# A change to a kernel

A Trainium2 kernel in raw Bass. Each change is traced through the code before it is run; then its result is given, and at the end why.

## The kernel

This version passes the check below. Parts that the changes do not touch are left out, as marked.

~~~python
import concourse.bass as bass
from concourse import mybir
from contextlib import ExitStack
import numpy as np
B, C, IMG = 8, 192, 16
WIN = 8
L = WIN * WIN
NH, HD = 12, 16
P = 128
N = B * IMG * IMG
NT = N // P
CH = C // 2
PAIRS = CH // (2 * HD)
E, F = 6, 768
FT = F // P
NREL = (2 * WIN - 1) ** 2
CAP = N + P
PADROW = E * CAP
NBLK = (2 * N + E * (P - 1)) // P
ROW = C + 2
SKIP = 1 << 20
EP = 8
PART = 3
PLACE = (0, 2, 1)
REST = C - P
NCH = 2 * E
EARLY = [("rest", 0), ("down", 0), ("rest", 1), ("down", 1), ("rest", 2), ("down", 2), ("rest", 3), ("down", 3),
# ... lines 28 to 30 left out
NPART = 2 * E + NCH
HW_F = F // 2
APART = (3, 5, 7, 9, 11, 13)
RC = 512
NSTEP = L * L // RC
MS = RC // L
GM = 14
NGRP = -(-L // GM)
# ... lines 39 to 45 stand in the diff
                  ("relrow", 2)):
    _at[_name] = (_n, _n + _w)
    _n += _w
NCONST = _n
def constants():
# ... lines 51 to 55 left out
    put("ident", np.eye(P))
    put("before", p[:, None] < p[None, :])
    put("parity", (p[:, None] // HD) % 2 == np.arange(2)[None, :])
# ... lines 59 to 127 stand in the diff
        gw_m = [xg[:, 0, CH:CG], xg[:, 1, 0:EP]]
        wo_c = [[pT[0:CH, 2 * n + k, 0:CH + k] for k in range(2)] for n in range(2)]
        crdi = qT[0:L, 0, 0:L].bitcast(i32)
        crdf = qT[0:L, 0, L:2 * L]
        crdc = qT[0:L, 1, 0:L // 2].bitcast(bf16)
# ... lines 133 to 136 left out
        padrow = row[1][1]
        rowin = [row[n][0] for n in range(2)]
# ... lines 139 to 143 left out
        seen = sb("seen", [P, E], bf16)
        slot_p = sb("slot_p", [P, 2, E])
# ... lines 146 to 169 stand in the diff
            a, b = (up_ps[:, 0, :], up_ps[:, 1, :]) if t.last() else (bank7, bank[3])
            return a[:, 0:3 * P], b[:, 0:3 * P]
        def gathered(m):
            g = m // GM
            at = up_ps[:, g, :] if g < 4 else bank[2][:, :]
# ... lines 175 to 177 left out
        def bank_y(par):
            return bank[1 + 2 * par]
# ... lines 180 to 185 left out
        ident = cst[:, slice(*_at["ident"])]
        before = cst[:, slice(*_at["before"])]
# ... lines 188 to 195 left out
        s_raw1 = [sem("s_raw10"), sem("s_raw11")]
        s_raw2 = [sem("s_raw20"), sem("s_raw21")]
        s_set, s_rel, s_apart = sem("s_set"), sem("s_rel"), sem("s_apart")
        s_parts, s_rows = sem("s_parts"), sem("s_rows")
        s_cast, p_crd, p_bc, s_hot, p_gat, s_bias = (sem(n) for n in ("s_cast", "p_crd", "p_bc", "s_hot", "p_gat", "s_bias"))
        s_hi, s_lo = sem("s_hi"), sem("s_lo")
# ... lines 202 to 211 left out
        s_scat = [sem("s_scat0"), sem("s_scat1")]
        p_tot, v_tab, v_gate, a_gate, s_pad = (sem(n) for n in ("p_tot", "v_tab", "v_gate", "a_gate", "s_pad"))
        s_rowin = [sem("s_rowin0"), sem("s_rowin1")]
        p_bx, p_up, p_hT, p_dn = (sem(n) for n in ("p_bx", "p_up", "p_hT", "p_dn"))
        a_hi, a_gelu, a_ylow = (sem(n) for n in ("a_hi", "a_gelu", "a_ylow"))
# ... lines 217 to 222 stand in the diff
        s_out = sem("s_out")
        FIRST, LAST = -2, NT + 2
# ... lines 225 to 233 left out
            def after(self, k):
                return not self.fixed or self.n >= k
# ... lines 236 to 246 stand in the diff
        block = ctx.enter_context(nc.Block())
        @block.sync
        def _(sp):
            def load_x(t):
                if not t.there():
                    return
                if t.after(2):
                    sp.wait_ge(p_x, t.n - 1)
# ... lines 255 to 264 stand in the diff
                kind, m = EARLY[n]
                if m >= 2:
                    sp.wait_ge(s_lo, EARLY.index((kind, m - 2)) + 1)
                if kind == "rest":
# ... lines 269 to 290 left out
                load_early(n)
            load_x(Tile(0, 3))
# ... lines 293 to 299 stand in the diff
                    if isinstance(i, int) and i == 0:
                        sp.wait_ge(s_lo, EARLY.index(("down", 2)) + 1)
                    else:
                        sp.wait_ge(s_lo, NEARLY + 2 * i - 1)
                    load_down(DOWN0 + i, 0)
                if r == 1 and (not isinstance(i, int) or i < E):
                    if isinstance(i, int) and i == 0:
                        sp.wait_ge(s_lo, EARLY.index(("rest", 4)) + 1)
                    else:
                        sp.wait_ge(s_lo, NEARLY + 2 * i)
                    load_first(i)
            for s in range(0, 3):
# ... lines 312 to 318 stand in the diff
            with sp.Fori(LOOP_A, E - 1) as i:
                slot_(i, 0)
# ... lines 321 to 326 left out
            def load_rows(b, par):
                if not isinstance(b, int) or b >= 2:
                    sp.wait_ge(v_ring, b - 1)
                at = sp.value_load(off_i[0:1, bass.ds(b, 1)], min_val=0, max_val=PADROW)
                if isinstance(b, int) and b == 0:
# ... lines 332 to 346 stand in the diff
                sp.dma_start(back[:, 2 * b:2 * b + 2, :], made_v[b]).then_inc(s_back[b], 16)
            for b in range(B):
                sp.wait_ge(a_z, b + 1)
                sp.dma_start(out_v[b], oc[b]).then_inc(s_out, 16)
            sp.wait_ge(s_out, 16 * B)
        @block.gpsimd
        def _(pool):
            def rstd_of(t, ready, mv_, veps_, rstd_, g_v, g_r, eps):
                if not t.there():
                    return
                wait_apart(pool, ready, t.n + 1)
                pool.tensor_scalar(veps_[:, :], mv_[:, 1:2], eps, None, ALU.add).then_inc(g_v, 1)
# ... lines 359 to 369 stand in the diff
                                   w2s[:, bass.ds(c * (FT // 2), FT // 2), 0:C].bitcast(f32), ALU.subtract).then_inc(s_lo, 1)
            def early_lo(n):
                pool.wait_ge(s_hi, n + 1)
                kind, m = EARLY[n]
                if kind == "rest":
# ... lines 375 to 417 left out
            for s in range(NT, LAST + 1):
                slot_(s // 2, s % 2)
# ... lines 420 to 440 stand in the diff
            for k, a in enumerate((0, NREL - P)):
                act.dma_start(relraw[:, k, :], relT[a:a + P, :]).then_inc(s_const, 16)
# ... lines 443 to 491 left out
            def slot_(i, r):
# ... lines 493 to 512 left out
                    second_row(old)
                if now.fixed and now.n == 0:
# ... lines 515 to 522 stand in the diff
            def down_hi(c, par):
                act.activation(w2s[:, bass.ds(c * (FT // 2), FT // 2), 0:C], raw2[par][:, :, :], ACT.Copy).then_inc(s_hi, 1)
            def early_hi(n):
# ... lines 526 to 532 stand in the diff
            for n in range(2):
# ... lines 534 to 549 left out
            def gelu(b):
# ... lines 551 to 582 stand in the diff
            act.wait_ge(v_gate, 3)
            second_apart(APART[0])
            for b in range(B):
                if b + 1 < len(APART):
# ... lines 587 to 591 left out
        def _(dve):
            dve.memset(ones_f, 1.0)
            dve.memset(gw[:, :, E:EP], 0.0).then_inc(s_ones, 1)
            dve.memset(ones[:, :], 1.0)
# ... lines 596 to 602 stand in the diff
                    dve.memset(row[n][k][:, C:ROW], 0.0)
            dve.memset(gb[:, E:EP], NEG).then_inc(s_set, 1)
# ... lines 605 to 619 left out
            def rel_part(k):
                of = relrest[k - 2] if k >= 2 else relraw
# ... lines 622 to 628 left out
            for k in range(2):
                ins = dve.scalar_tensor_tensor(out=gw_m[k], in0=up_ps[0:CH, 3, 0:EP], scalar=-1.0 / C, in1=gw[:, k, :],
# ... lines 631 to 639 left out
            def bias_of(g):
                a, b = g * GM, min(L, (g + 1) * GM)
                at = up_ps[:, g, :] if g < 4 else bank[2][:, :]
# ... lines 643 to 815 left out
            def then(ins):
                step[0] += 1
                ins.then_inc(v_tab, 1)
                dve.wait_ge(v_tab, step[0])
            dve.wait_ge(s_table, 16)
            dve.wait_ge(p_tot, 1)
            dve.tensor_tensor(upto_f[:, :], bank[0][0:1, 0:E], region[0:1, :], ALU.subtract)
# ... lines 823 to 845 stand in the diff
            dve.wait_ge(v_gate, 1)
            dve.reciprocal(gates[:, 0, :], gtmp[:, :]).then_inc(v_gate, 1)
            dve.wait_ge(v_gate, 2)
            dve.tensor_tensor(gates[:, 1, :], gates[:, 1, :], gates[:, 0, :], ALU.mult).then_inc(v_gate, 1)
            dve.memset(xe[REST:REST + 2, :].bitcast(f32), 1.0)
            def x_parts(b, par):
                dve.wait_ge(p_bx, b + 1)
# ... lines 853 to 870 stand in the diff
                    dve.wait_ge(s_made[par], 16 * turn)
# ... lines 872 to 894 stand in the diff
                        dve.wait_ge(s_back[t // 2], 16)
# ... lines 896 to 911 left out
        def _(pe):
            def mm(o, a, b_, start=True, stop=True):
                return pe.matmul(o, a, b_, start=start, stop=stop)
# ... lines 915 to 958 left out
            def exponentials(t):
# ... lines 960 to 970 left out
                for x_ in range(NH // 2):
                    o = banks_pT(t)[x_ // 3][:, (x_ % 3) * P:(x_ % 3 + 1) * P]
                    at = 4 * (x_ % PAIRS) + 2 * (x_ // PAIRS)
# ... lines 974 to 985 left out
            def project(t, pieces=range(4)):
# ... lines 987 to 990 left out
                for piece in pieces:
                    w_sb, half = (wq, wk)[piece // 2], piece % 2
# ... lines 993 to 1098 left out
            for m in range(2):
                for k in range(2):
                    at = (2 * m + k) * P
# ... lines 1102 to 1119 left out
            def expert(b):
                return pe.value_load(exp_i[0:1, bass.ds(b, 1)], min_val=0, max_val=E - 1)
            def rows_in(b, par, done):
                pe.wait_ge(s_rowin[par], done)
                if not isinstance(b, int) or b >= 1:
                    pe.wait_ge(v_bx, b)
# ... lines 1126 to 1141 stand in the diff
                    pe.wait_ge(v_lo, 2 * b)
                for f in range(FT):
                    ins = pe.transpose(up_ps[:, 2 + f // 3, (f % 3) * P:(f % 3 + 1) * P], hid[:, f * P:(f + 1) * P], ident)
                ins.then_inc(p_hT, 1)
            def down(b, par, e):
                if not isinstance(b, int) or b >= 2:
                    pe.wait_ge(v_yrow, b - 1)
                at2 = e * (FT * 2 * C)
                w2f = w2s[:, :, :].rearrange("p a c -> p (a c)")
# ... lines 1151 to 1158 stand in the diff
            pe.wait_ge(s_lo, NPART)
            pe.wait_ge(s_rows, 16 * 2)
            e_now = expert(0)
# ... lines 1162 to 1181 stand in the diff
                parts = [z[t % 4]]
                if t not in APART:
                    pe.wait_ge(v_z, t + 1 - sum(u < t for u in APART))
# ... lines 1185 to 1195 left out
def kernel(x, L0_conv_Wq, L0_conv_Wk, L0_conv_Wv, L0_conv_Wo_w, L0_conv_Wo_b, L0_conv_rel_pos_bias,
# ... lines 1197 to 1199 left out
    c, table, places = constants()
# ... lines 1201 to 1213 left out
~~~

## The check

Each version is built for the chip and then run in the instruction-level simulator with its race detector on. The run must end, and the outputs must be finite and agree with the reference within bounds. A version can fail by a data race, a semaphore race, a deadlock, NaN or inf, wrong values, a read of memory that it has not written, or a refusal by the build. The simulator fills memory that was never written with NaN and refuses most reads of bytes that still belong to an earlier tile.

## Change 1, to the kernel above

~~~diff
--- before.py
+++ after.py
@@ -39,7 +39,12 @@
 NLOAD = 6
 CG = C // 2 + EP
 CW = C + EP
-TABLE = 11
+TABLE = 18
+SING, PAIR = 7, 15
+NUNIT = SING + PAIR
+PIECE = 3
+PW = F // PIECE
+WIDE = 2 * P
 _at = {}
 _n = 0
 for _name, _w in (("ident", P), ("before", P), ("parity", 2), ("experts", 2 * E), ("region", E),
@@ -59,69 +64,84 @@
     put("experts", np.tile(np.arange(E), 2)[None, :])
     put("region", (np.arange(E) * CAP)[None, :])
     put("relrow", np.stack([p, np.where(p >= 2 * P - NREL, p + NREL - P, -1)], 1))
-    table = np.concatenate([np.repeat(np.arange(NBLK), E), (np.arange(E)[None, :] <= np.arange(E)[:, None]).reshape(-1),
-                            np.arange(NBLK) * P]).astype(np.float32)[None, :]
+    unit = np.concatenate([np.arange(SING), np.arange(PAIR)])
+    table = np.concatenate([np.repeat(unit, E), (np.arange(E)[None, :] <= np.arange(E)[:, None]).reshape(-1),
+                            unit * np.repeat([P, WIDE], [SING, PAIR])]).astype(np.float32)[None, :]
     place = 2 * (p[:, None, None] + P * np.arange(NT)[None, :, None]) + np.arange(2)[None, None, :]
     places = np.concatenate([place.reshape(P, 2 * NT), np.full((P, 1), SKIP)], 1).astype(np.int32)
     return c, table, places
-def program(nc, x, wqT, wkT, wvT, woT, wo_b, relT, coords, gate_w, gate_b, w1, b1, w2, b2,
+def program(nc, x, wqT, wkT, wvT, woT, wo_b, relT, coords, gate_w, gate_b, w1_in, b1, w2_in, b2,
             const_d, table_d, place_d, out):
     f32, f32r, i32, u32 = mybir.dt.float32, mybir.dt.float32r, mybir.dt.int32, mybir.dt.uint32
     bf16 = mybir.dt.bfloat16
     ALU, ACT, AX = mybir.AluOpType, mybir.ActivationFunctionType, mybir.AxisListType
     NEG = -3.0e38
-    routed = nc.dram_tensor("routed", [PADROW + P, ROW], f32, kind="Internal").ap()
+    routed = nc.dram_tensor("routed", [PADROW + WIDE, ROW], f32, kind="Internal").ap()
     made = nc.dram_tensor("made", [2 * N, C], f32, kind="Internal").ap()
     with ExitStack() as ctx:
-        def sb(name, shape, dt=f32):
-            return ctx.enter_context(nc.sbuf_tensor(name, shape, dt))
+        def sb(name, shape, dt=f32, stage=ctx):
+            return stage.enter_context(nc.sbuf_tensor(name, shape, dt))
         def sem(name):
             return ctx.enter_context(nc.semaphore(name))
         cst = sb("cst", [P, NCONST])
         places = sb("places", [P, 2 * NT + 1], i32)
-        wq, wk, wv = (sb(n, [CH, 2, C]) for n in ("wq", "wk", "wv"))
-        wo = sb("wo", [CH + 1, 2, 2 * CG])
-        gw = sb("gw", [CH, 2, EP])
-        xg = sb("xg", [CH, 2, CG])
         gb, lg = sb("gb", [P, EP]), sb("lg", [P, EP])
-        w1h, w1m, w1l = (sb(n, [P, E, F], f32r) for n in ("w1h", "w1m", "w1l"))
-        w1e = sb("w1e", [REST + 2, E, F], f32r)
+        w1 = sb("w1all", [P, E, PIECE, 4, PW], f32r)
+        w1h, w1l, w1m = (w1[:, :, :, n, :] for n in range(3))
+        w1e = w1[0:REST + 2, :, :, 3, :]
         w2s = sb("w2s", [P, E * FT, 2 * C], f32r)
         b2all = sb("b2all", [P, E * C])
-        raw1 = [sb(f"raw1_{n}", [P, F]) for n in range(2)]
-        raw2 = [sb(f"raw2_{n}", [P, FT // 2, C]) for n in range(2)]
-        bias = sb("bias", [P, 2, NH, L], bf16)
-        eye = sb("eye", [P, P], bf16)
         ones = sb("ones", [P, P], bf16)
-        earlier = sb("earlier", [P, P], bf16)
         arena = sb("arena", [P, 4 * RC])
-        c_block = arena[0:1, 3 * RC:3 * RC + NBLK * E].rearrange("p (a b) -> p a b", a=NBLK)
-        c_upto = arena[0:1, 3 * RC + NBLK * E:3 * RC + NBLK * E + E * E].rearrange("p (a b) -> p a b", a=E)
-        c_row = arena[0:1, 3 * RC + (NBLK + E) * E:3 * RC + (NBLK + E) * E + NBLK]
-        c_all = arena[0:1, 3 * RC:3 * RC + (NBLK + E) * E + NBLK]
-        split = sb("split", [P, 4 * RC], f32r)
-        hTh = split[:, 0:F].rearrange("p (f t) -> p f t", f=FT)
-        hTl = split[:, F:2 * F].rearrange("p (f t) -> p f t", f=FT)
+        c_block = arena[0:1, 3 * RC:3 * RC + NUNIT * E].rearrange("p (a b) -> p a b", a=NUNIT)
+        c_upto = arena[0:1, 3 * RC + NUNIT * E:3 * RC + NUNIT * E + E * E].rearrange("p (a b) -> p a b", a=E)
+        c_row = arena[0:1, 3 * RC + (NUNIT + E) * E:3 * RC + (NUNIT + E) * E + NUNIT]
+        c_all = arena[0:1, 3 * RC:3 * RC + (NUNIT + E) * E + NUNIT]
         ytok = sb("ytok", [P, NT, 2 * CG])
-        b1raw = b2all[0:E, 0:F]
-        b1parts = [w1l[0:E, E - 1 - k, :] for k in range(2)]
-        xin = [sb("xin", [CH, 2, P]), arena[0:CH, RC:RC + 2 * P].rearrange("p (k n) -> p k n", k=2)]
-        xpad = sb("xpad", [P, ROW])
+        with ExitStack() as attention:
+            def early(name, shape, dt=f32):
+                return sb(name, shape, dt, attention)
+            wq, wk, wv = (early(n, [CH, 2, C]) for n in ("wq", "wk", "wv"))
+            wo = early("wo", [CH + 1, 2, 2 * CG])
+            gw = early("gw", [CH, 2, EP])
+            xg = early("xg", [CH, 2, CG])
+            raw1 = [early(f"raw1_{n}", [P, F]) for n in range(2)]
+            raw2 = [early(f"raw2_{n}", [P, FT // 2, C]) for n in range(2)]
+            bias = early("bias", [P, 2, NH, L], bf16)
+            eye = early("eye", [P, P], bf16)
+            earlier = early("earlier", [P, P], bf16)
+            xin0 = early("xin", [CH, 2, P])
+            xpad = early("xpad", [P, ROW])
+            xnT = early("xnT", [CH, 2, P])
+            qT = early("qT", [CH, 2, P])
+            kbd = early("kbd", [CH, 2, 2, 2, L])
+            vbd = [early(f"vbd{n}", [P, 2, NH // 2, 2, HD + 1]) for n in range(2)]
+            soft = early("soft", [P, 3 * NH * L])
+            oT = early("oT", [CH + 1, 2, P])
+            osb = early("osb", [P, C])
+        with ExitStack() as experts_stage:
+            def late(name, shape, dt=f32):
+                return sb(name, shape, dt, experts_stage)
+            fix = late("fix", [P, PIECE, 4, PW], f32r)
+            xh, xl, xm, xe = (late(n, [P, WIDE], f32r) for n in ("xh", "xl", "xm", "xe"))
+            hTh, hTl = (late(n, [P, FT, WIDE], f32r) for n in ("hTh", "hTl"))
+            wide = late("wide", [P, FT, WIDE])
+            ylow = [late(f"ylow{n}", [P, C]) for n in range(2)]
+        with ExitStack() as end:
+            z = [sb(f"z{n}", [P, C], f32, end) for n in range(4)]
+            apart = [sb(f"apart{n}", [P, C], f32, end) for n in range(len(APART))]
+            oc_more = [sb(f"oc{n}", [CH, 2, 2 * P], f32, end) for n in range(4)]
+        hid = wide[:, 0:3, :].rearrange("p a b -> p (a b)")
+        b1raw = b2all[0:E, 0:F].rearrange("e (q c) -> e q c", q=PIECE)
+        b1parts = [w1l[0:E, E - 1 - k, :, :] for k in range(2)]
+        xin = [xin0, arena[0:CH, RC:RC + 2 * P].rearrange("p (k n) -> p k n", k=2)]
         xn = xpad[:, 0:C]
-        xnT = sb("xnT", [CH, 2, P])
-        qT = sb("qT", [CH, 2, P])
-        kbd = sb("kbd", [CH, 2, 2, 2, L])
-        vbd = [sb(f"vbd{n}", [P, 2, NH // 2, 2, HD + 1]) for n in range(2)]
-        soft = sb("soft", [P, 3 * NH * L])
         prob = [soft[:, n * NH * L:(n + 1) * NH * L].rearrange("p (h m) -> p h m", h=NH) for n in range(2)]
         pT = soft[:, 2 * NH * L:3 * NH * L].rearrange("p (a b) -> p a b", a=NH // 2)
         hot = [ytok[:, 4:NT, :].rearrange("p a c -> p (a c)").bitcast(bf16)[:, 0:L * L].rearrange("p (m l) -> p m l", m=L),
                soft[:, :].bitcast(bf16)[:, 0:L * L].rearrange("p (m l) -> p m l", m=L)]
-        hid = pT[:, :, :].rearrange("p a b -> p (a b)")
-        oT = sb("oT", [CH + 1, 2, P])
         rmax = sb("rmax", [P, NH])
         inv = sb("inv", [P, NH])
-        osb = sb("osb", [P, C])
         relraw, *relrest = (osb[:, n * 2 * NH:(n + 1) * 2 * NH].rearrange("p (k h) -> p k h", k=2) for n in range(3))
         rel3 = osb[:, 6 * NH:9 * NH].bitcast(bf16).rearrange("p (k h t) -> p k h t", k=2, t=3)
         ones_f = xnT[0:CH, 0, 0:CH]
@@ -146,24 +166,23 @@
         slot = [sb(f"slot{n}", [P, 2], i32) for n in range(2)]
         gates = sb("gates", [P, 2, NT])
         gtmp = sb("gtmp", [P, NT])
-        tot_i, nb_i = (sb(n, [1, E], i32) for n in ("tot_i", "nb_i"))
-        tot_f, nb_f, last_f, upto_f, hop = (sb(n, [1, E]) for n in ("tot_f", "nb_f", "last_f", "upto_f", "hop"))
-        lead = sb("lead", [1, E + 1])
-        tri = arena[0:1, 0:E * E].rearrange("p (a b) -> p a b", a=E)
-        past, past_n = (arena[0:1, n * RC:n * RC + NBLK * E].rearrange("p (a b) -> p a b", a=NBLK) for n in (1, 2))
-        exp_f, base_f, off_f = (sb(n, [1, NBLK]) for n in ("exp_f", "base_f", "off_f"))
-        exp_i, off_i = (sb(n, [1, NBLK], i32) for n in ("exp_i", "off_i"))
-        xh, xl, xm, xe = (split[:, 2 * F + n * P:2 * F + (n + 1) * P] for n in range(4))
-        ylow = [prob[n][:, 6:9, :].rearrange("p a b -> p (a b)") for n in range(2)]
+        tot_i, nb_i, two_i = (sb(n, [1, E], i32) for n in ("tot_i", "nb_i", "two_i"))
+        tot_f, nb_f, two_f, upto_f, room, swap = (sb(n, [1, E]) for n in ("tot_f", "nb_f", "two_f", "upto_f", "room", "swap"))
+        upto_two = sb("upto_two", [1, E])
+        count_of, last_of, hop_of = ([sb(f"{n}{k}", [1, E]) for k in range(2)] for n in ("count_of", "last_of", "hop_of"))
+        lead_of = [sb(f"lead_of{k}", [1, E + 1]) for k in range(2)]
+        tri = [arena[0:1, k * E * E:(k + 1) * E * E].rearrange("p (a b) -> p a b", a=E) for k in range(3)]
+        past, past_n = (arena[0:1, n * RC:n * RC + NUNIT * E].rearrange("p (a b) -> p a b", a=NUNIT) for n in (1, 2))
+        exp_f, base_f, off_f = (sb(n, [1, NUNIT]) for n in ("exp_f", "base_f", "off_f"))
+        exp_i, off_i = (sb(n, [1, NUNIT], i32) for n in ("exp_i", "off_i"))
         ring = sb("ring", [P, NBLK], i32)
         dest = [sb(f"dest{n}", [P, 1], i32) for n in range(2)]
-        free = [arena[:, n * 4 * P:(n + 1) * 4 * P] for n in range(4)] + [bias[:, :, :, :].bitcast(f32).rearrange("p t a b -> p (t a b)"), hid, raw1[0], raw1[1]]
-        oc = [part[0:CH, 0:4 * P].rearrange("p (k n) -> p k n", k=2) for part in free]
+        free = [arena[:, n * 4 * P:(n + 1) * 4 * P] for n in range(4)]
+        oc = [part[0:CH, 0:4 * P].rearrange("p (k n) -> p k n", k=2) for part in free] + oc_more
         back = w2s[:, 0:NT, :].bitcast(f32)
-        apart = [raw2[n % 2].rearrange("p f c -> p (f c)")[:, n // 2 * C:(n // 2 + 1) * C] for n in range(6)]
-        z = [prob[n % 2][:, n // 2 * 3:n // 2 * 3 + 3, :].rearrange("p a b -> p (a b)") for n in range(4)]
         bank = [ctx.enter_context(nc.psum_tensor(f"bank{n}", [P, 512], f32)) for n in range(4)]
         up_ps = ctx.enter_context(nc.psum_tensor("up_ps", [P, 4, 512], f32))
+        up_flat = up_ps[:, 0:2, :].rearrange("p n c -> p (n c)")[:, 0:F]
         s_ps = up_ps[:, 0:3, 0:2 * P]
         bank7 = up_ps[:, 3, :]
         def banks_pT(t):
@@ -217,6 +236,8 @@
         v_lo, v_bxh, v_bx, v_ring, v_yrow = (sem(n) for n in ("v_lo", "v_bxh", "v_bx", "v_ring", "v_yrow"))
         s_b2, g_b2 = sem("s_b2"), sem("g_b2")
         s_made = [sem("s_made0"), sem("s_made1")]
+        s_fix = [sem(f"s_fix{n}") for n in range(PIECE)]
+        p_wup, a_wgelu, a_whi, v_wlo, p_wdn = (sem(n) for n in ("p_wup", "a_wgelu", "a_whi", "v_wlo", "p_wdn"))
         s_back = [sem(f"s_back{n}") for n in range(B)]
         s_table = sem("s_table")
         v_z1, v_z, p_z, a_z, a_apart, v_lone = (sem(n) for n in ("v_z1", "v_z", "p_z", "a_z", "a_apart", "v_lone"))
@@ -236,11 +257,15 @@
         def wait_apart(eng, semaphore, value):
             eng.wait_ge(semaphore, value)
             eng.sem_inc(s_apart, 1)
+        def pieces(ap):
+            return ap.rearrange("p (q c) -> p q c", q=PIECE)
+        def piece_of(part, e):
+            return part[:, bass.ds(e, 1), :, :].rearrange("p a q c -> p (a q) c")
         def windows(ap):
             return ap.rearrange("p (i w j) -> p w i j", i=WIN, w=2)
         def windowed(ap):
             return ap.rearrange("p (w i j) -> p w i j", w=2, i=WIN)
-        w2_v = w2.rearrange("e (k f p) n -> (e k) p f n", k=2, p=P)
+        w2_v = w2_in.rearrange("e (k f p) n -> (e k) p f n", k=2, p=P)
         x_v = x.rearrange("b (k p) h w -> b p k (h w)", p=CH)
         out_v = out.rearrange("b (k p) h w -> b p k (h w)", p=CH)
         made_v = made.rearrange("(b t p k) c -> b p t (k c)", b=B, p=P, k=2)
@@ -255,10 +280,10 @@
                 sp.dma_start(xin[t.par][:, :, :], x_v[bass.ds(t.pair, 1), :, :, t.par * P:(t.par + 1) * P]
                              .rearrange("b p k n -> (b p) k n")).then_inc(s_xin[t.par], 16)
             def load_first(e):
-                sp.dma_start(raw1[0][:, :], w1[bass.ds(e, 1), 0:P, :].rearrange("a p f -> (a p) f")).then_inc(s_raw1[0], 16)
+                sp.dma_start(raw1[0][:, :], w1_in[bass.ds(e, 1), 0:P, :].rearrange("a p f -> (a p) f")).then_inc(s_raw1[0], 16)
             def load_rest(e):
                 for n in range(2):
-                    sp.dma_start(raw1[e % 2][n * REST:(n + 1) * REST, :], w1[e, P:C, :]).then_inc(s_raw1[e % 2], 16)
+                    sp.dma_start(raw1[e % 2][n * REST:(n + 1) * REST, :], w1_in[e, P:C, :]).then_inc(s_raw1[e % 2], 16)
             def load_down(c, par):
                 sp.dma_start(raw2[par][:, :, :], w2_v[bass.ds(c, 1), :, :, :].rearrange("a p f n -> (a p) f n")).then_inc(s_raw2[par], 16)
             def load_early(n):
@@ -293,7 +318,8 @@
             sp.wait_ge(g_dst, 3)
             sp.dma_start(routed[0:PADROW, :].rearrange("(e r) c -> r e c", e=E)[0:P, :, :],
                          padrow[:, :].unsqueeze(1).to_broadcast([P, E, ROW])).then_inc(s_pad, 16)
-            sp.dma_start(routed[PADROW:PADROW + P, :], padrow[:, :]).then_inc(s_pad, 16)
+            sp.dma_start(routed[PADROW:PADROW + WIDE, :].rearrange("(e r) c -> r e c", e=2),
+                         padrow[:, :].unsqueeze(1).to_broadcast([P, 2, ROW])).then_inc(s_pad, 16)
             def slot_(i, r):
                 load_x(Tile(i, r + 4))
                 if r == 0 and (not isinstance(i, int) or DOWN0 + i < NCH):
@@ -312,7 +338,7 @@
                 slot_(s // 2, s % 2)
             sp.wait_ge(s_parts, 2)
             for k in range(2):
-                sp.dma_start(w1e[REST + k:REST + k + 1, :, :].bitcast(f32),
+                sp.dma_start(w1e[REST + k:REST + k + 1, :, :, :].bitcast(f32),
                              b1parts[k].bitcast(f32)).then_inc(s_rows, 16)
             for s in range(3, 2 * LOOP_A):
                 slot_(s // 2, s % 2)
@@ -332,15 +358,37 @@
                     for n in range(2):
                         sp.wait_ge(s_scat[n], 32 * (NT // 2))
                 sp.dma_start(rowin[par][:, :], routed[bass.ds(at, P), :]).then_inc(s_rowin[par], 16)
+            def load_weights(p):
+                e = sp.value_load(exp_i[0:1, bass.ds(p + SING, 1)], min_val=0, max_val=E - 1)
+                for q in range(PIECE):
+                    if not isinstance(p, int) or p >= 1:
+                        sp.wait_ge(p_wup, PIECE * p - (PIECE - 1 - q))
+                    sp.dma_start(fix[:, q, 0:3, :].rearrange("p s c -> p (s c)"),
+                                 w1[:, bass.ds(e, 1), q, 0:3, :].rearrange("p a s c -> p (a s c)")).then_inc(s_fix[q], 16)
+                    sp.dma_start(fix[0:REST + 2, q, 3, :],
+                                 w1e[:, bass.ds(e, 1), q, :].rearrange("p a c -> p (a c)")).then_inc(s_fix[q], 16)
+            def load_pair(p):
+                sp.wait_ge(v_ring, SING + 2 * p)
+                at = sp.value_load(off_i[0:1, bass.ds(p + SING, 1)], min_val=0, max_val=PADROW)
+                for n in range(2):
+                    sp.dma_start(rowin[n][:, :], routed[bass.ds(at + n * P, P), :]).then_inc(s_rowin[n], 16)
             sp.wait_ge(s_pad, 16 * 2)
             sp.wait_ge(v_tab, TABLE)
             load_rows(0, 0)
             load_rows(1, 1)
-            with sp.Fori(1, NBLK // 2) as i:
-                load_rows(2 * i, 0)
-                load_rows(2 * i + 1, 1)
-            if NBLK % 2:
-                load_rows(NBLK - 1, 0)
+            sp.wait_ge(s_lo, NPART)
+            sp.wait_ge(s_rows, 16 * 2)
+            load_weights(0)
+            for b in range(2, SING):
+                load_rows(b, b % 2)
+            load_pair(0)
+            load_pair(1)
+            load_weights(1)
+            load_pair(2)
+            with sp.Fori(2, PAIR - 1) as p:
+                load_weights(p)
+                load_pair(p + 1)
+            load_weights(PAIR - 1)
             for n in range(2):
                 sp.wait_ge(s_made[n], 16 * ((NBLK + 1 - n) // 2))
             for b in range(B):
@@ -359,11 +407,10 @@
                 pool.wait_ge(g_v, t.n + 1)
                 pool.tensor_tensor(rstd_[:, :], veps_[:, :], half_neg[:, :], ALU.pow).then_inc(g_r, 1)
             def first_lo(e):
-                pool.tensor_tensor(w1l[:, bass.ds(e, 1), :].rearrange("p a f -> p (a f)"), raw1[0][:, :],
-                                   w1h[:, bass.ds(e, 1), :].rearrange("p a f -> p (a f)").bitcast(f32),
+                pool.tensor_tensor(piece_of(w1l, e), pieces(raw1[0][:, :]), piece_of(w1h, e).bitcast(f32),
                                    ALU.subtract).then_inc(s_lo, 1)
             def rest_lo(e):
-                pool.tensor_tensor(w1e[0:REST, e, :], raw1[e % 2][0:REST, :], w1m[0:REST, e, :].bitcast(f32),
+                pool.tensor_tensor(w1e[0:REST, e, :, :], pieces(raw1[e % 2][0:REST, :]), w1m[0:REST, e, :, :].bitcast(f32),
                                    ALU.subtract).then_inc(s_lo, 1)
             def down_lo(c, par):
                 pool.tensor_tensor(w2s[:, bass.ds(c * (FT // 2), FT // 2), C:2 * C], raw2[par][:, :, :],
@@ -420,21 +467,23 @@
             bound = pool.to_reg(2 * N - 1)
             pool.wait_ge(v_tab, TABLE)
             pool.wait_ge(s_b2, 16)
-            def add_b2(b, par):
-                e = pool.value_load(exp_i[0:1, bass.ds(b, 1)], min_val=0, max_val=E - 1)
+            def add_b2(b, par, e):
                 pool.wait_ge(a_ylow, b + 1)
                 pool.tensor_tensor(ylow[par][:, :], ylow[par][:, :], b2all[:, bass.ds(e * C, C)], ALU.add).then_inc(g_b2, 1)
             def store_rows(b, par):
-                add_b2(b, par)
                 wait_apart(pool, v_yrow, b + 1)
                 pool.indirect_dma_start(
                     out=made[:, :], out_offset=bass.IndirectOffsetOnAxis(ap=dest[par][:, :], axis=0),
                     in_=yrow[par][:, 0:C], in_offset=None, bounds_check=bound, oob_is_err=False).then_inc(s_made[par], 16)
-            with pool.Fori(0, NBLK // 2) as i:
-                store_rows(2 * i, 0)
-                store_rows(2 * i + 1, 1)
-            if NBLK % 2:
-                store_rows(NBLK - 1, 0)
+            for b in range(SING):
+                add_b2(b, b % 2, pool.value_load(exp_i[0:1, b:b + 1], min_val=0, max_val=E - 1))
+                store_rows(b, b % 2)
+            with pool.Fori(0, PAIR) as p:
+                e_pair = pool.value_load(exp_i[0:1, bass.ds(p + SING, 1)], min_val=0, max_val=E - 1)
+                for n in range(2):
+                    add_b2(2 * p + SING + n, n, e_pair)
+                for n in range(2):
+                    store_rows(2 * p + SING + n, n)
         @block.scalar
         def _(act):
             act.dma_start(cst[:, :], const_d).then_inc(s_const, 16)
@@ -515,8 +564,7 @@
                     early_hi(9)
                 if r == 0 and (not isinstance(i, int) or 1 <= i <= E):
                     act.wait_ge(s_raw1[0], 16 * E + 16 * i)
-                    act.activation(w1h[:, bass.ds(i - 1, 1), :].rearrange("p a f -> p (a f)"), raw1[0][:, :],
-                                   ACT.Copy).then_inc(s_hi, 1)
+                    act.activation(piece_of(w1h, i - 1), pieces(raw1[0][:, :]), ACT.Copy).then_inc(s_hi, 1)
                 if r == 1 and (not isinstance(i, int) or 0 <= i and DOWN0 + i < NCH):
                     act.wait_ge(s_raw2[0], 16 * DOWN0 // 2 + 16 * (i + 1))
                     down_hi(DOWN0 + i, 0)
@@ -526,7 +574,7 @@
                 kind, m = EARLY[n]
                 if kind == "rest":
                     act.wait_ge(s_raw1[m % 2], 32 * (m // 2 + 1))
-                    act.activation(w1m[:, m, :], raw1[m % 2][:, :], ACT.Copy).then_inc(s_hi, 1)
+                    act.activation(w1m[:, m, :, :], pieces(raw1[m % 2][:, :]), ACT.Copy).then_inc(s_hi, 1)
                 else:
                     act.wait_ge(s_raw2[m % 2], 16 * (m // 2 + 1))
                     down_hi(m, m % 2)
@@ -551,32 +599,50 @@
                 act.wait_ge(p_up, b + 1)
                 if not isinstance(b, int) or b >= 1:
                     act.wait_ge(p_hT, b)
-                act.activation(hid.rearrange("p (n c) -> p n c", n=2), up_ps[:, 0:2, 0:HW_F], ACT.Gelu).then_inc(a_gelu, 1)
+                act.activation(hid, up_flat, ACT.Gelu).then_inc(a_gelu, 1)
             def hi(b):
                 act.wait_ge(p_hT, b + 1)
                 if not isinstance(b, int) or b >= 1:
                     act.wait_ge(p_dn, b)
                 for n in range(2):
-                    act.activation(hTh[:, 3 * n:3 * n + 3, :], up_ps[:, 2 + n, 0:3 * P].rearrange("p (a b) -> p a b", a=3),
+                    act.activation(hTh[:, 3 * n:3 * n + 3, 0:P], up_ps[:, 2 + n, 0:3 * P].rearrange("p (a b) -> p a b", a=3),
                                    ACT.Copy).then_inc(a_hi, 1)
             def ylow_(b, par):
                 act.wait_ge(p_dn, b + 1)
                 if not isinstance(b, int) or b >= 2:
                     act.wait_ge(v_yrow, b - 1)
                 act.activation(ylow[par][:, :], bank_y(par)[:, C:2 * C], ACT.Copy).then_inc(a_ylow, 1)
-            def blk(b, par):
+            def wide_gelu(p, q):
+                act.wait_ge(p_wup, PIECE * p + q + 1)
+                if not isinstance(p, int) or p >= 1:
+                    act.wait_ge(v_wlo, PIECE * p - (PIECE - 1 - q))
+                act.activation(wide[:, 2 * q:2 * q + 2, :], up_ps[:, q, :].rearrange("p (f t) -> p f t", f=2),
+                               ACT.Gelu).then_inc(a_wgelu, 1)
+            def wide_hi(p, q):
+                act.wait_ge(a_wgelu, PIECE * p + q + 1)
+                act.activation(hTh[:, 2 * q:2 * q + 2, :], wide[:, 2 * q:2 * q + 2, :], ACT.Copy).then_inc(a_whi, 1)
+            def wide_low(p):
+                act.wait_ge(p_wdn, p + 1)
+                for n in range(2):
+                    act.wait_ge(v_yrow, 2 * p + SING - 1 + n)
+                    act.activation(ylow[n][:, :], bank_y(n)[:, C:2 * C], ACT.Copy).then_inc(a_ylow, 1)
+            gelu(0)
+            for b in range(SING - 1):
                 hi(b)
-                if not isinstance(b, int) or b + 1 < NBLK:
-                    gelu(b + 1)
-                ylow_(b, par)
-            gelu(0)
-            blk(0, 0)
-            blk(1, 1)
-            with act.Fori(1, (NBLK - 1) // 2) as i:
-                blk(2 * i, 0)
-                blk(2 * i + 1, 1)
-            for b in range((NBLK - 1) // 2 * 2, NBLK):
-                blk(b, b % 2)
+                gelu(b + 1)
+                ylow_(b, b % 2)
+            hi(SING - 1)
+            for q in range(PIECE):
+                wide_gelu(0, q)
+            ylow_(SING - 1, (SING - 1) % 2)
+            for q in range(PIECE):
+                wide_hi(0, q)
+            with act.Fori(1, PAIR) as p:
+                wide_low(p - 1)
+                for q in range(PIECE):
+                    wide_gelu(p, q)
+                    wide_hi(p, q)
+            wide_low(PAIR - 1)
             def second_apart(t):
                 act.wait_ge(s_back[t // 2], 16)
                 act.activation(apart[APART.index(t)], back[:, t, C:2 * C], ACT.Copy, scale=gates[:, 1, t:t + 1]).then_inc(a_apart, 1)
@@ -596,7 +662,8 @@
             dve.memset(oT[CH:CH + 1, :, :], 1.0)
             dve.memset(half_neg[:, :], -0.5)
             dve.memset(bias[L:P, 1, :, :], 0.0)
-            dve.memset(lead[:, :], 0.0)
+            for k in range(2):
+                dve.memset(lead_of[k][:, :], 0.0)
             for n in range(2):
                 dve.memset(vbd[n][:, :, :, :, :], 0.0)
                 for k in range(2):
@@ -823,23 +890,50 @@
             then(dve.scalar_tensor_tensor(out=tot_f[:, :], in0=bank[0][0:1, 0:E], scalar=-1.0, in1=region[0:1, :],
                                           op0=ALU.add, op1=ALU.subtract))
             then(dve.tensor_copy(tot_i[:, :], tot_f[:, :]))
-            then(dve.tensor_scalar(nb_i[:, :], tot_i[:, :], 7, None, ALU.arith_shift_right))
-            then(dve.tensor_copy(nb_f[:, :], nb_i[:, :]))
-            nbb = nb_f[:, :].unsqueeze(1)
-            dve.tensor_tensor(tri[:, :, :], c_upto, nbb.to_broadcast([1, E, E]), ALU.mult)
-            dve.tensor_scalar(hop[:, :], nb_f[:, :], -float(P), float(CAP), ALU.mult, ALU.add)
-            then(dve.scalar_tensor_tensor(out=lead[:, 0:E], in0=nb_f[:, :], scalar=-float(P), in1=upto_f[:, :],
+            dve.tensor_scalar(nb_i[:, :], tot_i[:, :], 7, None, ALU.arith_shift_right)
+            then(dve.tensor_scalar(two_i[:, :], tot_i[:, :], 8, None, ALU.arith_shift_right))
+            dve.tensor_copy(nb_f[:, :], nb_i[:, :])
+            then(dve.tensor_copy(two_f[:, :], two_i[:, :]))
+            dve.scalar_tensor_tensor(out=lead_of[0][:, 0:E], in0=nb_f[:, :], scalar=-float(P), in1=upto_f[:, :],
+                                     op0=ALU.mult, op1=ALU.add)
+            then(dve.tensor_tensor(tri[2], c_upto, two_f[:, :].unsqueeze(1).to_broadcast([1, E, E]), ALU.mult))
+            then(dve.tensor_reduce(upto_two[:, :], tri[2], AX.X, ALU.add))
+            then(dve.tensor_tensor(room[:, :], two_f[:, :], upto_two[:, :], ALU.subtract))
+            then(dve.tensor_scalar(swap[:, :], room[:, :], upto_two[:, E - 1:E], -float(PAIR), ALU.add, ALU.add))
+            then(dve.scalar_tensor_tensor(out=room[:, :], in0=swap[:, :], scalar=0.0, in1=two_f[:, :], op0=ALU.max, op1=ALU.min))
+            then(dve.tensor_tensor(count_of[1][:, :], two_f[:, :], room[:, :], ALU.subtract))
+            then(dve.scalar_tensor_tensor(out=count_of[0][:, :], in0=count_of[1][:, :], scalar=-2.0, in1=nb_f[:, :],
                                           op0=ALU.mult, op1=ALU.add))
-            dve.tensor_reduce(last_f[:, :], tri[:, :, :], AX.X, ALU.add)
-            then(dve.tensor_tensor(hop[:, :], hop[:, :], lead[:, 0:E], ALU.subtract))
-            dve.tensor_tensor(past[:, :, :], c_block, last_f[:, :].unsqueeze(1).to_broadcast([1, NBLK, E]), ALU.is_ge)
-            then(dve.tensor_tensor(hop[:, :], hop[:, :], lead[:, 1:E + 1], ALU.add))
+            dve.scalar_tensor_tensor(out=lead_of[1][:, 0:E], in0=count_of[0][:, :], scalar=float(P), in1=lead_of[0][:, 0:E],
+                                     op0=ALU.mult, op1=ALU.add)
+            for k in range(2):
+                dve.tensor_tensor(tri[k], c_upto, count_of[k][:, :].unsqueeze(1).to_broadcast([1, E, E]), ALU.mult)
+            for k in range(2):
+                ins = dve.tensor_scalar(hop_of[k][:, :], count_of[k][:, :], -float((P, WIDE)[k]), float(CAP), ALU.mult, ALU.add)
+            then(ins)
+            for k in range(2):
+                dve.tensor_reduce(last_of[k][:, :], tri[k], AX.X, ALU.add)
+            for k in range(2):
+                ins = dve.tensor_tensor(hop_of[k][:, :], hop_of[k][:, :], lead_of[k][:, 0:E], ALU.subtract)
+            then(ins)
+            part = [slice(0, SING), slice(SING, NUNIT)]
+            for k, n in enumerate((SING, PAIR)):
+                dve.tensor_tensor(past[:, part[k], :], c_block[:, part[k], :],
+                                  last_of[k][:, :].unsqueeze(1).to_broadcast([1, n, E]), ALU.is_ge)
+            for k in range(2):
+                ins = dve.tensor_tensor(hop_of[k][:, :], hop_of[k][:, :], lead_of[k][:, 1:E + 1], ALU.add)
+            then(ins)
             dve.tensor_reduce(exp_f[:, :], past[:, :, :], AX.X, ALU.add)
-            then(dve.tensor_tensor(past_n[:, :, :], past[:, :, :], hop[:, :].unsqueeze(1).to_broadcast([1, NBLK, E]), ALU.mult))
+            for k, n in enumerate((SING, PAIR)):
+                ins = dve.tensor_tensor(past_n[:, part[k], :], past[:, part[k], :],
+                                        hop_of[k][:, :].unsqueeze(1).to_broadcast([1, n, E]), ALU.mult)
+            then(ins)
             dve.tensor_scalar(exp_i[:, :], exp_f[:, :], float(E - 1), None, ALU.min)
             then(dve.tensor_reduce(base_f[:, :], past_n[:, :, :], AX.X, ALU.add))
-            then(dve.scalar_tensor_tensor(out=off_f[:, :], in0=base_f[:, :], scalar=lead[:, 0:1], in1=c_row,
-                                          op0=ALU.add, op1=ALU.add))
+            for k in range(2):
+                ins = dve.scalar_tensor_tensor(out=off_f[:, part[k]], in0=base_f[:, part[k]], scalar=lead_of[k][:, 0:1],
+                                               in1=c_row[:, part[k]], op0=ALU.add, op1=ALU.add)
+            then(ins)
             then(dve.tensor_scalar(off_i[:, :], off_f[:, :], float(PADROW), None, ALU.min))
             dve.wait_ge(a_gate, 1)
             dve.tensor_scalar(gtmp[:, :], gates[:, 1, :], 1.0, None, ALU.add).then_inc(v_gate, 1)
@@ -853,18 +947,41 @@
                 if not isinstance(b, int) or b >= 1:
                     dve.wait_ge(p_up, b)
                 first, rest = bank[0][:, 0:P], bank[0][0:REST, P:2 * P]
-                dve.tensor_copy(xh, first)
+                dve.tensor_copy(xh[:, 0:P], first)
+                dve.tensor_copy(xe[0:REST, 0:P], rest)
+                dve.tensor_copy(xm[0:REST, 0:P], rest).then_inc(v_bxh, 1)
+                dve.tensor_copy(ring[:, bass.ds(b, 1)], rowin[par][:, C:C + 1].bitcast(i32)).then_inc(v_ring, 1)
+                dve.wait_ge(v_bxh, b + 1)
+                dve.tensor_tensor(xl[:, 0:P], first, xh[:, 0:P].bitcast(f32), ALU.subtract)
+                dve.tensor_tensor(xm[REST:P, 0:P], rest, xm[0:REST, 0:P].bitcast(f32), ALU.subtract).then_inc(v_bx, 1)
+            def wide_high(p):
+                dve.wait_ge(p_bx, p + SING + 1)
+                if isinstance(p, int) and p == 0:
+                    dve.wait_ge(p_up, SING)
+                else:
+                    dve.wait_ge(p_wup, PIECE * p)
+                first, rest = bank[0][:, 0:WIDE], bank[0][0:REST, WIDE:2 * WIDE]
+                dve.tensor_copy(xh[:, :], first)
                 dve.tensor_copy(xe[0:REST, :], rest)
                 dve.tensor_copy(xm[0:REST, :], rest).then_inc(v_bxh, 1)
-                dve.tensor_copy(ring[:, bass.ds(b, 1)], rowin[par][:, C:C + 1].bitcast(i32)).then_inc(v_ring, 1)
-                dve.wait_ge(v_bxh, b + 1)
-                dve.tensor_tensor(xl, first, xh.bitcast(f32), ALU.subtract)
+                for n in range(2):
+                    dve.tensor_copy(ring[:, bass.ds(2 * p + SING + n, 1)], rowin[n][:, C:C + 1].bitcast(i32)).then_inc(v_ring, 1)
+            def wide_rest(p):
+                first, rest = bank[0][:, 0:WIDE], bank[0][0:REST, WIDE:2 * WIDE]
+                dve.wait_ge(v_bxh, p + SING + 1)
+                dve.tensor_tensor(xl[:, :], first, xh[:, :].bitcast(f32), ALU.subtract)
                 dve.tensor_tensor(xm[REST:P, :], rest, xm[0:REST, :].bitcast(f32), ALU.subtract).then_inc(v_bx, 1)
+            def wide_lo(p, q):
+                dve.wait_ge(a_whi, PIECE * p + q + 1)
+                if not isinstance(p, int) or p >= 1:
+                    dve.wait_ge(p_wdn, p)
+                dve.tensor_tensor(hTl[:, 2 * q:2 * q + 2, :], wide[:, 2 * q:2 * q + 2, :],
+                                  hTh[:, 2 * q:2 * q + 2, :].bitcast(f32), ALU.subtract).then_inc(v_wlo, 1)
             def lo(b):
                 for n in range(2):
                     dve.wait_ge(a_hi, 2 * b + n + 1)
-                    dve.tensor_tensor(hTl[:, 3 * n:3 * n + 3, :], up_ps[:, 2 + n, 0:3 * P].rearrange("p (a b) -> p a b", a=3),
-                                      hTh[:, 3 * n:3 * n + 3, :].bitcast(f32), ALU.subtract).then_inc(v_lo, 1)
+                    dve.tensor_tensor(hTl[:, 3 * n:3 * n + 3, 0:P], up_ps[:, 2 + n, 0:3 * P].rearrange("p (a b) -> p a b", a=3),
+                                      hTh[:, 3 * n:3 * n + 3, 0:P].bitcast(f32), ALU.subtract).then_inc(v_lo, 1)
             def y_out(b, par, turn):
                 dve.wait_ge(g_b2, b + 1)
                 if not isinstance(b, int) or b >= 2:
@@ -872,23 +989,36 @@
                 dve.wait_ge(v_ring, b + 1)
                 dve.tensor_copy(dest[par][:, :], ring[:, bass.ds(b, 1)])
                 dve.tensor_tensor(yrow[par][:, 0:C], bank_y(par)[:, 0:C], ylow[par][:, :], ALU.add).then_inc(v_yrow, 1)
+            def wide_out(p):
+                for n in range(2):
+                    y_out(2 * p + SING + n, n, p + (SING + 1 - n) // 2)
             x_parts(0, 0)
             x_parts(1, 1)
-            def blk(b, par, turn):
+            for b in range(SING):
                 lo(b)
-                if not isinstance(b, int) or b + 2 < NBLK:
-                    x_parts(b + 2, par)
-                if not isinstance(b, int) or b >= 1:
-                    y_out(b - 1, 1 - par, turn)
-            blk(0, 0, 0)
-            blk(1, 1, 0)
-            blk(2, 0, 0)
-            with dve.Fori(1, (NBLK - 3) // 2) as i:
-                blk(2 * i + 1, 1, i)
-                blk(2 * i + 2, 0, i)
-            for b in range((NBLK - 3) // 2 * 2 + 1, NBLK):
-                blk(b, b % 2, (b - 1) // 2)
-            y_out(NBLK - 1, (NBLK - 1) % 2, (NBLK - 1) // 2)
+                if b + 2 < SING:
+                    x_parts(b + 2, b % 2)
+                else:
+                    wide_high(b + 2 - SING)
+                    wide_rest(b + 2 - SING)
+                if b >= 1:
+                    y_out(b - 1, 1 - b % 2, (b - 1) // 2)
+            y_out(SING - 1, (SING - 1) % 2, (SING - 1) // 2)
+            for q in range(PIECE):
+                wide_lo(0, q)
+            def wide_blk(p, more):
+                wide_out(p - 1)
+                for q in range(PIECE - 1):
+                    wide_lo(p, q)
+                if more:
+                    wide_high(p + 1)
+                wide_lo(p, PIECE - 1)
+                if more:
+                    wide_rest(p + 1)
+            with dve.Fori(1, PAIR - 1) as p:
+                wide_blk(p, True)
+            wide_blk(PAIR - 1, False)
+            wide_out(PAIR - 1)
             def gated(t, k):
                 if k == 0:
                     if t % 2 == 0:
@@ -1126,16 +1256,52 @@
                 pe.transpose(bank[0][:, 0:P], rowin[par][:, 0:P], ident)
                 ins = pe.transpose(bank[0][0:REST, P:2 * P], rowin[par][:, P:C], ident)
                 ins.then_inc(p_bx, 1)
+            products = [(xh, 0, P), (xl, 0, P), (xh, 1, P), (xm, 2, P), (xe, 3, REST + 2)]
             def up(b, e):
                 pe.wait_ge(v_bx, b + 1)
                 if not isinstance(b, int) or b >= 1:
                     pe.wait_ge(a_gelu, b)
-                products = [(xh, w1h, P), (xl, w1h, P), (xh, w1l, P), (xm, w1m, P), (xe, w1e, REST + 2)]
+                for q in range(PIECE):
+                    for k, (part, of, rows) in enumerate(products):
+                        w_e = w1[0:rows].rearrange("p a q s c -> p (a q s c)")[:, bass.ds((e * PIECE + q) * 4 * PW + of * PW, PW)]
+                        ins = mm(up_ps[:, q // 2, q % 2 * PW:(q % 2 + 1) * PW], part[0:rows, 0:P], w_e, start=k == 0,
+                                 stop=k == len(products) - 1)
+                ins.then_inc(p_up, 1)
+            def wide_up(p):
+                pe.wait_ge(v_bx, p + SING + 1)
+                for q in range(PIECE):
+                    pe.wait_ge(s_fix[q], 32 * p + 32)
+                    if not isinstance(p, int) or p >= 1:
+                        pe.wait_ge(a_wgelu, PIECE * p - (PIECE - 1 - q))
+                    elif q == 2:
+                        pe.wait_ge(v_lo, 2 * SING)
+                    for f in range(2):
+                        for k, (part, of, rows) in enumerate(products):
+                            ins = mm(up_ps[:, q, f * WIDE:(f + 1) * WIDE], fix[0:rows, q, of, f * P:(f + 1) * P],
+                                     part[0:rows, :], start=k == 0, stop=k == len(products) - 1)
+                    ins.then_inc(p_wup, 1)
+            def wide_rows(p):
                 for n in range(2):
-                    for k, (part, w_sb, rows) in enumerate(products):
-                        w_e = w_sb[0:rows, :, :].rearrange("p a f -> p (a f)")[:, bass.ds(e * F + n * HW_F, HW_F)]
-                        ins = mm(up_ps[:, n, 0:HW_F], part[0:rows, :], w_e, start=k == 0, stop=k == len(products) - 1)
-                ins.then_inc(p_up, 1)
+                    pe.wait_ge(s_rowin[n], 16 * p + 16 * ((SING + 1 - n) // 2 + 1))
+                pe.wait_ge(v_bx, p + SING)
+                for n in range(2):
+                    pe.transpose(bank[0][:, n * P:(n + 1) * P], rowin[n][:, 0:P], ident)
+                    ins = pe.transpose(bank[0][0:REST, WIDE + n * P:WIDE + (n + 1) * P], rowin[n][:, P:C], ident)
+                ins.then_inc(p_bx, 1)
+            def wide_down(p):
+                e = pe.value_load(exp_i[0:1, bass.ds(p + SING, 1)], min_val=0, max_val=E - 1)
+                w2f = w2s[:, :, :].rearrange("p a c -> p (a c)")
+                pe.wait_ge(v_yrow, 2 * p + SING)
+                for f in range(FT):
+                    if f % 2 == 0:
+                        pe.wait_ge(v_wlo, PIECE * p + f // 2 + 1)
+                    at = e * (FT * 2 * C) + f * 2 * C
+                    for n in range(2):
+                        mm(bank_y(n)[:, 0:2 * C], hTh[:, f, n * P:(n + 1) * P], w2f[:, bass.ds(at, 2 * C)], start=f == 0,
+                           stop=False)
+                        ins = mm(bank_y(n)[:, 0:C], hTl[:, f, n * P:(n + 1) * P], w2f[:, bass.ds(at, C)], start=False,
+                                 stop=f == FT - 1)
+                ins.then_inc(p_wdn, 1)
             def hidT(b):
                 pe.wait_ge(a_gelu, b + 1)
                 if not isinstance(b, int) or b >= 1:
@@ -1151,8 +1317,8 @@
                 for f in range(FT):
                     if f % 3 == 0:
                         pe.wait_ge(v_lo, 2 * b + f // 3 + 1)
-                    mm(bank_y(par)[:, 0:2 * C], hTh[:, f, :], w2f[:, bass.ds(at2 + f * 2 * C, 2 * C)], start=f == 0, stop=False)
-                    ins = mm(bank_y(par)[:, 0:C], hTl[:, f, :], w2f[:, bass.ds(at2 + f * 2 * C, C)], start=False,
+                    mm(bank_y(par)[:, 0:2 * C], hTh[:, f, 0:P], w2f[:, bass.ds(at2 + f * 2 * C, 2 * C)], start=f == 0, stop=False)
+                    ins = mm(bank_y(par)[:, 0:C], hTl[:, f, 0:P], w2f[:, bass.ds(at2 + f * 2 * C, C)], start=False,
                              stop=f == FT - 1)
                 ins.then_inc(p_dn, 1)
             pe.wait_ge(v_tab, TABLE)
@@ -1162,20 +1328,24 @@
             rows_in(0, 0, 16)
             up(0, e_now)
             rows_in(1, 1, 16)
-            def blk(b, par, nxt, done):
+            for b in range(SING):
                 hidT(b)
-                if nxt >= 1:
+                if b + 1 < SING:
                     up(b + 1, expert(b + 1))
-                if nxt >= 2:
-                    rows_in(b + 2, par, done)
-                down(b, par, expert(b))
-            blk(0, 0, 2, 32)
-            blk(1, 1, 2, 32)
-            with pe.Fori(1, (NBLK - 2) // 2) as i:
-                blk(2 * i, 0, 2, 16 * i + 32)
-                blk(2 * i + 1, 1, 2, 16 * i + 32)
-            for b in range((NBLK - 2) // 2 * 2, NBLK):
-                blk(b, b % 2, min(2, NBLK - 1 - b), 16 * (b // 2) + 32)
+                else:
+                    wide_up(0)
+                if b + 2 < SING:
+                    rows_in(b + 2, b % 2, 16 * (b // 2) + 32)
+                else:
+                    wide_rows(b + 2 - SING)
+                down(b, b % 2, expert(b))
+            with pe.Fori(0, PAIR - 2) as p:
+                wide_down(p)
+                wide_up(p + 1)
+                wide_rows(p + 2)
+            wide_down(PAIR - 2)
+            wide_up(PAIR - 1)
+            wide_down(PAIR - 1)
             for t in range(NT):
                 if t % 2 == 0 and t >= 4:
                     pe.wait_ge(a_z, t // 2 - 1)
~~~

### Trace

1. The hunks in order.
- Constants: TABLE 11→18; SING 7, PAIR 15, NUNIT 22; PIECE 3, PW 256, WIDE 256. The host table has 22 units.
- `routed` grows to PADROW+256 rows. `sb` gains `stage`, and w1h/w1l/w1m/w1e become parts of `w1all`.
- The stages `attention`, `experts_stage` and `end` are opened and closed one after another. `rmax`, `inv`, `ring`, `exp_i` and others are still made by plain `sb` after them.
- New semaphores are s_fix, p_wup, a_wgelu, a_whi, v_wlo and p_wdn.
- Sync: `load_weights`, `load_pair`, and a wider padding store. Pool: `add_b2` takes e, and there is a pair loop.
- Scalar: wide_gelu, wide_hi, wide_low. Vector: the table arithmetic and wide_*. Tensor: `up` in three pieces, wide_up, wide_rows, wide_down.

2. Unit count. NBLK = (4096 + 6·127)//128 = 4858//128 = 37, and 7 + 2·15 = 37. At most 16 full pairs can occur; with 16, at most 5 odd blocks remain, so moving one pair out gives 7 singles. The split fits.

3. TABLE. The `then` calls are tot_f, tot_i, two_i, two_f, tri[2], upto_two, room, swap, room, count1, count0, hop, hop, hop, past_n, base_f, off_f, off_i. That is 18, equal to TABLE. `count_of[0]` signals before `lead_of[1]` reads it. Closed.

4. Row loading. `load_pair(p)` waits `v_ring >= 7+2p`: 7 for p=0, 9 for p=1, 35 for p=14. `wide_rows(0)` waits s_rowin0 at 16·(4+1)=80, after four singles and one pair, and s_rowin1 at 64, after three singles and one pair. At p=14 the values are 304 and 288, equal to 19 and 18 loads. Each wait demands the whole count so far. Closed.

5. Is there a cycle at the changeover? In the Tensor loop, b=5 does hidT(5), up(6), wide_rows(0), down(5). Vector b=4 has given x_parts(6), so v_bx reaches 7. Vector b=5 runs wide_high(0) after p_bx 8 and p_up 7, both produced. Tensor b=6 runs wide_up(0); q=2 waits v_lo 14, given by lo(6), which precedes wide_high(1). The latter waits p_wup 3 and p_bx 9, both reachable. Sync load_weights(1) waits p_wup 1, 2, 3. A middle trip, p=7, waits p_wup 19, 20, 21. The last, p=14, waits 40, 41, 42. No cycle.

6. PSUM. Wide piece q uses bank q of up_ps. Its two 256-column groups run one after the other, so the second `start` clears only bits of a finished group, as the Trainium skill's page "PSUM — Partial Sum Buffer" describes. Narrow up puts q=0,1 in bank 0 and q=2 in bank 1, and `up_flat` reads 768 contiguous floats. wide_down writes bank 1 and bank 3 after v_yrow 2p+7, so the readers are finished. Closed.

7. hid lies on wide[:, 0:3]. wide_gelu(0,0) waits p_wup 1, behind hidT(6) in Tensor order, and matmuls complete in program order. hTh is rewritten by wide_hi(0) only after ylow_(6) has waited p_dn 7. Closed.

8. Which addresses do the stages use? `attention` holds wq, wk, wv (1536 B each), wo 1664, gw 64, xg 832, raw1 6144, raw2 4608, bias 3072, eye and earlier 512, xin 1024, xpad 776, xnT, qT and oT 1024 each, kbd 2048, vbd 3264, soft 9216, osb 768: 41672 B. `experts_stage` holds fix 12288, x parts 4096, hTh/hTl 12288, wide 6144, ylow 1536: 36352 B. `end` holds 3072+4608+8192 = 15872 B.
Permanent ones before them: w1all 73728, w2s 55296, b2all 4608, ones 256, arena 8192, ytok 13312, so 155392 B plus cst, places, gb and lg. Kept apart, all of these are over 249000 B, above the roughly 212992 B usable. Closing each stage must therefore release its bytes, and the build fits only with the stages overlaid.

9. Are the handovers between stages ordered? load_weights(0) overwrites wq.. and raw1 after v_tab 18, s_lo NPART and s_rows. `end` buffers are written after s_back, which follows s_made for all 37 stores. These overlays are plausible.

10. What do the tensors allocated after the three `with` blocks receive? `rmax = sb("rmax", [P, NH])` and `inv = sb("inv", [P, NH])` are printed after `end` has closed, with `stage=ctx`. A tensor is deallocated on leaving its context, so the next allocation starts from the freed space, which is where wq began. Nothing printed reserves the 41672 B maximum of the stages. The statistics, `half_neg`, `row`, `slot`, `gates`, `lead_of`, `exp_i`, `off_i` and `ring` share this path where their `sb` calls follow it. `lead_of`, `gates`, `exp_i`, `off_i` and `ring` visibly do.

11. Does any wait order them against the attention tensors? At the start Vector runs `dve.memset(lead_of[k][:, :], 0.0)` and other memsets with only signals to their own consumers. The freed space holds the weight tensors, filled by DMAs at the start. Those loads are left out, but no printed wait stands between them and these memsets. In the attention loop, rmax and inv take 96 B from the head of the space, inside wq, while `project` reads wq on Tensor. Before this change rmax and wq had separate bytes, so no old wait was needed to order that pair.

12. Later the same bytes are `fix`. Sync's `load_weights` writes 12288 B there while exp_i, off_i and ring are being read and written by Sync, Pool, Tensor and Vector. For p >= 1, the `ring` copy by Vector and the fix DMA of the same pair p have no wait between them. Wrong experts and offsets would follow, but later than the collisions of step 11.

13. Weighing. The pair protocol, table count, banks and waits all hold. The unclosed place is the reuse of freed stage space by permanent tensors. Its first effect is unordered access between start-up DMAs or Tensor reads of the weights and Vector writes of small tensors, which the race detector meets before outputs are compared. Wrong values rank second, should those accesses happen to be ordered. The forecast is a data race.

Verdict before the run: it fails with a data race (chance of passing: 32 in 100).

### Result

The version was refused by the build.

~~~text
ValueError: only gpsimd can initiate dmas that cast (dtypes that differ, or float32r to float32r), but attempted to cast in_=AP(tensor=SBTensorHandle(name='w1all', shape=VecI64([128, 6, 3, 4, 256]), dtype=dt.float32r, base_partition=0, manual_sbuf_range=None, manual_base_name=None, donated_from=None), offset=RuntimeValue(val=BinaryOp(left=RuntimeValue(val=RegisterHandle(name="SP_tmp_load_exp_i_208", engine=SP), min_val=0, max_val=5, guaranteed_mod_val=0, out_of_modulus=1), right=RuntimeValue(val=3072, min_val=3072, max_val=3072, guaranteed_mod_val=0, out_of_modulus=3072), op=mult), min_val=0, max_val=15360, guaranteed_mod_val=0, out_of_modulus=3072), ap=[[18432, 128], [1, 768]], const_val=None, runtime_checks=(), dep_tracking_offset=None) to out=AP(tensor=SBTensorHandle(name='fix', shape=VecI64([128, 3, 4, 256]), dtype=dt.float32r, base_partition=0, manual_sbuf_range=None, manual_base_na
  line 1381, in kernel: program(nc, *args)
  line 273, in program: @block.sync
  line 381, in _: load_weights(0)
  line 366, in load_weights: sp.dma_start(fix[:, q, 0:3, :].rearrange("p s c -> p (s c)"),
~~~

## Trying a fix

The message refuses a DMA on Sync: only gpsimd may start one that casts, and float32r to float32r counts. Source `w1all` is float32r [128, 6, 3, 4, 256]; destination `fix` is float32r [128, 3, 4, 256], its text cut. The source has 768 elements, 3·PW, so it is the first DMA of `load_weights`, which the change added; the `w1e` DMA beside it has the same slip. A repair must view both sides as float32, as the `b1parts` DMA does, since moving them to Pool would change its queue order. A second build fault lies behind: `oc_more` holds tensor handles, and `sp.dma_start(out_v[b], oc[b])` wants an access pattern. `apart` and `z` became handles likewise, where they had been slices, so all three lists get slices where they are made.

~~~diff
--- before.py
+++ after.py
@@ -129,7 +129,7 @@
             ylow = [late(f"ylow{n}", [P, C]) for n in range(2)]
         with ExitStack() as end:
-            z = [sb(f"z{n}", [P, C], f32, end) for n in range(4)]
-            apart = [sb(f"apart{n}", [P, C], f32, end) for n in range(len(APART))]
-            oc_more = [sb(f"oc{n}", [CH, 2, 2 * P], f32, end) for n in range(4)]
+            z = [sb(f"z{n}", [P, C], f32, end)[:, :] for n in range(4)]
+            apart = [sb(f"apart{n}", [P, C], f32, end)[:, :] for n in range(len(APART))]
+            oc_more = [sb(f"oc{n}", [CH, 2, 2 * P], f32, end)[:, :, :] for n in range(4)]
         hid = wide[:, 0:3, :].rearrange("p a b -> p (a b)")
         b1raw = b2all[0:E, 0:F].rearrange("e (q c) -> e q c", q=PIECE)
@@ -364,8 +364,8 @@
                     if not isinstance(p, int) or p >= 1:
                         sp.wait_ge(p_wup, PIECE * p - (PIECE - 1 - q))
-                    sp.dma_start(fix[:, q, 0:3, :].rearrange("p s c -> p (s c)"),
-                                 w1[:, bass.ds(e, 1), q, 0:3, :].rearrange("p a s c -> p (a s c)")).then_inc(s_fix[q], 16)
-                    sp.dma_start(fix[0:REST + 2, q, 3, :],
-                                 w1e[:, bass.ds(e, 1), q, :].rearrange("p a c -> p (a c)")).then_inc(s_fix[q], 16)
+                    sp.dma_start(fix[:, q, 0:3, :].rearrange("p s c -> p (s c)").bitcast(f32),
+                                 w1[:, bass.ds(e, 1), q, 0:3, :].rearrange("p a s c -> p (a s c)").bitcast(f32)).then_inc(s_fix[q], 16)
+                    sp.dma_start(fix[0:REST + 2, q, 3, :].bitcast(f32),
+                                 w1e[:, bass.ds(e, 1), q, :].rearrange("p a c -> p (a c)").bitcast(f32)).then_inc(s_fix[q], 16)
             def load_pair(p):
                 sp.wait_ge(v_ring, SING + 2 * p)
~~~

The weight transfers become float32 to float32 with the same shapes, bytes and increments, and every member of `oc`, `z` and `apart` is an access pattern again. No wait or space changes. The risk left is a fault hidden by the refusal: `rmax`, `exp_i`, `ring` and others are made after the stages close and may lie on `wq` or `fix`, which would race. That keeps the chance below even. Chance of passing: 42 in 100.

The patched version failed with a data race.

~~~text
RaceCondition: Single-core race (core 0)
WRITE(wo) without proper synchronization with prior op WRITE(lead_of0) which is DVE instruction #7, but this WRITE is only synchronized with DVE instructions through #0. The current op is SDMA packets on HWDGE queue of SP (qSPDynamicHW) engines 0,1,2,3,4,5,6,7,8,9,10,11,12,13,14,15 (#3 on engine 0).
Prior Instruction I-1630 : DVE Memset out=[dt.float32@lead_of0_set:[[7, 1], [1, 7]]] mode=Const constant=0 
Current Instruction I-55 :  SP DMACopy out=[dt.float32@wo_set:[[416, 96], [208, 2], [1, 96]]] in=[dt.float32@in_woT_set:[[192, 96], [18432, 2], [1, 96]]] queue=qSPDynamicHW mode=Copy oob_is_err=True cce_op=AluOpType.bypass single_packet=False ant_dge_precooked=True  update:S[s_wol]+=16
~~~

### A second try, on top of the first

The build refusals are gone; the race that they hid, step 10's, now shows. The Sync DMA that writes `wo` (208·4 bytes, two rows) meets the Vector memset of `lead_of0`, which the DMA follows with Vector ordered only through #0. The memset is #7. The change closes `attention`, `experts_stage` and `end`, then allocates permanent tensors with `stage=ctx` from their freed bytes. The repair here keeps those bytes reserved, since `exp_i` and `ring` live on beside `fix`, where no start-up wait would help. The largest stage is `attention`: 41672 bytes, 41696 with `xpad` padded from 776 to 800, so 10424 floats. The printed list of staged writes shows one more weak place: the memset into `xe` precedes the wait for `p_bx`, and its bytes 15360 to 16384 lie on `raw2`, which Pool reads. It must wait for `s_lo`.

~~~diff
--- before.py
+++ after.py
@@ -132,4 +132,5 @@
             apart = [sb(f"apart{n}", [P, C], f32, end)[:, :] for n in range(len(APART))]
             oc_more = [sb(f"oc{n}", [CH, 2, 2 * P], f32, end)[:, :, :] for n in range(4)]
+        sb("staged", [P, 10424])
         hid = wide[:, 0:3, :].rearrange("p a b -> p (a b)")
         b1raw = b2all[0:E, 0:F].rearrange("e (q c) -> e q c", q=PIECE)
@@ -942,4 +943,5 @@
             dve.wait_ge(v_gate, 2)
             dve.tensor_tensor(gates[:, 1, :], gates[:, 1, :], gates[:, 0, :], ALU.mult).then_inc(v_gate, 1)
+            dve.wait_ge(s_lo, NPART)
             dve.memset(xe[REST:REST + 2, :].bitcast(f32), 1.0)
             def x_parts(b, par):
~~~

The placeholder starts where the stages started, so every later tensor lies beyond them. Space should suffice: the old kernel held the same large tensors plus `split`, 8192 bytes, more than the new small ones add. Tensor already waits for `s_lo` before `p_bx`, so Vector's wait can close no cycle. What may remain is a race between two stages, or a wrong count in the pair loops, neither of which has yet been run to the end. Chance of passing: 70 in 100.

The patched version passed the check.

The run confirms the bitcasts, the slices and the reserved bytes together; the patched version was not run on a chip. The patch cures the faults and keeps the pair design. `sb("staged", [P, 10424])` keeps 41696 bytes from the permanent tensors made later, while the three stages still share them. The second try gives a wrong size for the load of `wo`: by the message it writes, in each partition, two runs of 96 floats whose starts are 208·4 bytes apart. No run tested the slices, or the `s_lo` wait before the memset of `xe`, alone, and no message shows the second build fault that the first try gives as the reason for the slices. "It must wait for `s_lo`" is unproven: no message names that pair, and other waits may order it.

## Why change 1 failed

The Trainium skill's page "DMA: Bandwidth & Descriptors" gives the rule that decides the refusal: a cast is SWDGE only, and a float32r source is read as float32, so a float32r destination always casts. The kernel's bias-row DMA from SP was protected by `.bitcast(f32)` on `w1e` and on `b1parts[k]`, and the changed version keeps those bitcasts.

The second fault is one of lifetime. A tensor is freed when its context closes, and the next allocation may take its bytes. Before the change every tensor was made by `ctx.enter_context`, so `lead` and `wo` were alive together and had bytes of their own. No wait had to order the memset against the load.

The stages may share bytes with one another, because their uses follow one another. The tensors made by plain `sb` after them are used together with the stages, so they need bytes that no stage covers.

On a chip. The build refuses this version, so no program exists and nothing reaches a chip.

The trace in hindsight. Steps 5 and 9 took up `load_weights` only for its waits and the bytes it overwrites. No step checked the dtypes of `fix` and `w1` against the issuing engine, so step 13 put a data race first, while the build refused the version before anything ran. The printed `.bitcast(f32)` on the neighbouring SP DMA into `w1e` showed the need.

Steps 10 and 11 named the second fault, and the first try's run bears them out: once the build accepted the version, the memset of `lead_of[k]` raced with the load of `wo`.

Step 12 claims a collision of `fix` with `exp_i` and `ring` without computing their addresses, and no run showed that pair.

Step 2 says that at most 16 full pairs can occur. That holds for pairs filled with 256 rows, but `NBLK` rounds each expert up to whole blocks, and two blocks of one expert make a pair even if the second is partly filled, so 37 blocks allow up to 18 pairs. The conclusion still holds: pairs above 15 are split into singles, which leaves at most 37 - 30 = 7, and with 15 pairs or fewer the six experts leave at most 6 odd blocks.

To carry over. When a change adds a DMA on the sync or scalar queue, check that it does not cast before tracing any ordering: the two dtypes must agree, and a float32r source or destination needs a bitcast to float32. When it frees tensors early, ask what each later allocation then lies on.
